# A change to a kernel

A Trainium2 kernel in raw Bass. Each change is traced through the code before it is run; then its result is given, and at the end why.

## The inputs

From the reference program:

~~~python
kernel_name = 'mk_prb_d1_jaxref_r2_97a8f7'
~~~

The reference program's inputs, by name, type and shape:

~~~text
L0_attn_x: float32 [1, 8192, 512]
L0_attn_W_zf: float32 [512, 256]
L0_attn_b_zf: float32 [256]
L0_attn_W_hf: float32 [512, 256]
L0_attn_b_hf: float32 [256]
L0_attn_W_zs: float32 [512, 256]
L0_attn_b_zs: float32 [256]
L0_attn_W_hs: float32 [512, 256]
L0_attn_b_hs: float32 [256]
L0_attn_W_g: float32 [512, 512]
L0_attn_b_g: float32 [512]
L0_ffn_Ws1: float32 [512, 256]
L0_ffn_Ws2: float32 [256, 512]
L0_ffn_W1: float32 [8, 512, 256]
L0_ffn_W2: float32 [8, 256, 512]
L0_ffn_Wr: float32 [512, 8]
~~~

## The kernel

This version passes the check below. Parts that the changes do not touch are left out, as marked.

~~~python
from contextlib import ExitStack
import concourse.bass as bass
from concourse import mybir
F32 = mybir.dt.float32
F32R = mybir.dt.float32r
I32 = mybir.dt.int32
ALU = mybir.AluOpType
ACT = mybir.ActivationFunctionType
AX_X = mybir.AxisListType.X
P = 128
TOK = 512
SB = TOK // P
EPS = 1e-5
def minlstm_gated_moe_kernel(
    nc, x, w_zf, b_zf, w_hf, b_hf, w_zs, b_zs, w_hs, b_hs, w_g, b_g, w_s1, w_s2, w_e1, w_e2, w_r, out
):
    _, S, D = x.shape
    DF = w_zf.shape[1]
    F = w_s1.shape[1]
    NE = w_r.shape[1]
    NT = S // TOK
    NB = S // P
    K = D // P
    KF = F // P
    assert 2 * DF == D and K == 4 and SB == 4 and KF == 2 and NT % 2 == 0 and S % TOK == 0
    Q = 32
    NQ = P // Q
    G = TOK // Q
    assert D == NQ * P and K == NQ
    NPJ = 6
    PU = 4 * K + KF
# ... lines 32 to 34 left out
    x_v = x.rearrange("a (b p) d -> p (a b) d", p=P)
    out_v = out.rearrange("a (b p) d -> p (a b) d", p=P)
    x_quad = x.rearrange("a (b r) (q j) -> q r (a b) j", r=Q, q=NQ)
    out_quad = out.rearrange("a (b r) (q j) -> q r (a b) j", r=Q, q=NQ)
    ctx = ExitStack()
    with ctx:
        def sb(name, shape, dt=F32):
            return ctx.enter_context(nc.sbuf_tensor(name, shape, dt))
        def sem(name):
            return ctx.enter_context(nc.semaphore(name))
        wz_hi, wz_lo = sb("wz_hi", [P, K, D], F32R), sb("wz_lo", [P, K, D], F32R)
        wh_hi, wh_lo = sb("wh_hi", [P, K, D], F32R), sb("wh_lo", [P, K, D], F32R)
        wg_hi, wg_lo = sb("wg_hi", [P, K, D], F32R), sb("wg_lo", [P, K, D], F32R)
        w1_hi, w1_lo = sb("w1_hi", [P, K, F], F32R), sb("w1_lo", [P, K, F], F32R)
        w2_hi, w2_lo = sb("w2_hi", [P, KF, D], F32R), sb("w2_lo", [P, KF, D], F32R)
# ... lines 50 to 64 stand in the diff
        a = sb("a", [P, 2, TOK])
        zh = sb("zh", [P, 2, TOK])
        h = sb("h", [P, K, TOK])
        h_hi, h_lo = sb("h_hi", [P, K, TOK], F32R), sb("h_lo", [P, K, TOK], F32R)
        gate = sb("gate", [P, K, TOK])
        relu = sb("relu", [P, KF, TOK])
# ... lines 71 to 76 stand in the diff
        fb_relu_out = relu[:, 0, 0:F]
        w1_in = fb_hid
        bias = sb("bias", [P, 3 * K])
        bias_rows, bias_cols = sb("bias_rows", [Q, 2, Q]), sb("bias_cols", [Q, 2 * Q])
        neg_bz = sb("neg_bz", [P, K])
        ident = sb("ident", [P, P])
# ... lines 83 to 88 left out
        fb_gap, fb_is_one = sb("fb_gap", [P, SB]), sb("fb_is_one", [P, SB])
        fb_prob = sb("fb_prob", [P, SB, NE])
        flag = sb("flag", [1, 1], I32)
# ... lines 92 to 100 stand in the diff
        ident_zeroed, ident_ready, const_ready = sem("ident_zeroed"), sem("ident_ready"), sem("const_ready")
# ... lines 102 to 108 stand in the diff
        products_done = sem("products_done")
        z_a_ready, zh_ready, scan_done = sem("z_a_ready"), sem("zh_ready"), sem("scan_done")
        h_hi_ready, h_lo_ready = sem("h_hi_ready"), sem("h_lo_ready")
        relu_ready, hid_ready = sem("relu_ready"), sem("hid_ready")
# ... lines 113 to 118 stand in the diff
        OUT = [12, 14, 16, 17]
        FFN1_DONE = FFN1 + KF
        def pj_bank(u):
            return pj[u % NPJ]
        def reached(eng, semaphore, value):
            if not (isinstance(value, int) and value <= 0):
                eng.wait_ge(semaphore, value)
# ... lines 126 to 131 left out
        fb_loaded, fb_xn_ready, fb_turned, fb_xT_ready = (
            sem(n) for n in ("fb_loaded", "fb_xn_ready", "fb_turned", "fb_xT_ready"))
        fb_w_loaded, fb_hid_done, fb_relu, fb_hid_ready = (
            sem(n) for n in ("fb_w_loaded", "fb_hid_done", "fb_relu", "fb_hid_ready"))
        fb_hid_turned, fb_hidT_ready, fb_y_done, fb_y_added = (
            sem(n) for n in ("fb_hid_turned", "fb_hidT_ready", "fb_y_done", "fb_y_added"))
        fb_routed, fb_route = sem("fb_routed"), sem("fb_route")
# ... lines 139 to 204 stand in the diff
                        sp.wait_ge(fb_y_done, (t * NE + e) * SB + 1)
                        sp.dma_start(fb_w1, w_e1[bass.ds(e, 1), :, :].rearrange("a (k p) f -> p (a k) f", p=P)).then_inc(fb_w_loaded, 16)
# ... lines 207 to 213 stand in the diff
            pool.memset(minus_half[:, :], -0.5).then_inc(const_ready, 1)
            pool.memset(ones[:, :], 1.0).then_inc(const_ready, 1)
            pool.wait_ge(ident_zeroed, 1)
            pool.affine_select(out=ident[:, :], in_=ident[:, :], compare_op=ALU.not_equal, fill=1.0,
# ... lines 218 to 220 left out
            for part, b, row in ((0, b_zf, 0), (0, b_zs, 8), (0, b_hf, 16), (0, b_hs, 24), (1, b_g, 0)):
                n = b.shape[0] // Q
                pool.dma_start(bias_rows[row:row + n, part, :], b.rearrange("(n c) -> n c", c=Q)).then_inc(bias_loaded, 16)
# ... lines 224 to 296 stand in the diff
                    act.activation(relu[:, f, :], pj_bank(FFN1 + f)[:, :], ACT.Relu).then_inc(relu_ready, 1)
                    if f == 0:
# ... lines 299 to 312 stand in the diff
            tiles(act, one_tile)
        @block.vector
        def _(dve):
            def ln_stats(t):
                reached(dve, x_loaded, 16 * t)
                reached(dve, mean_var_ready, SB * t)
                for s in range(SB):
                    dve.bn_stats(stats[:, s, :], x_tok[:, s, :]).then_inc(stats_ready, 1)
# ... lines 321 to 327 stand in the diff
                dve.wait_ge(mean_var_ready, SB * t + SB)
# ... lines 329 to 352 stand in the diff
                                  ALU.subtract).then_inc(hid_lo_ready, 1)
            def routing_bound():
                wr_i = wr_in[:, :, :].rearrange("p k (i a) -> p k i a", a=1).to_broadcast([P, K, NE, NE])
                wr_j = wr_in[:, :, :].rearrange("p k (a j) -> p k a j", a=1).to_broadcast([P, K, NE, NE])
                dve.wait_ge(w_loaded["r"], 16)
                dve.tensor_tensor(pair[:, :, :, 0:NE], wr_i, wr_j, ALU.subtract).then_inc(bound_step, 1)
# ... lines 359 to 364 left out
            def routing_flag():
# ... lines 366 to 368 left out
                dve.tensor_scalar(safe[:, :], far[:, :], SAFE_DIST, None, ALU.is_lt).then_inc(bound_step, 1)
                dve.wait_ge(bound_step, 6)
                dve.tensor_scalar(flag[:, :], safe[:, :], -1.0, 1.0, ALU.mult, ALU.add).then_inc(flag_ready, 1)
            def lo_part(t, c):
                dve.wait_ge(h_hi_ready, K * t + c + 1)
                dve.tensor_tensor(h_lo[:, c, :], h[:, c, :], h_hi[:, c, :].bitcast(F32),
# ... lines 375 to 381 stand in the diff
                    dve.scalar_tensor_tensor(zh[:, c % 2, :], pj_bank(Z_H + 2 * c + 1)[:, :], bias[:, K + c:K + c + 1],
                                             z[:, c % 2, :], ALU.add, ALU.mult).then_inc(zh_ready, 1)
                    if c:
                        lo_part(t, c - 1)
                    elif not last:
# ... lines 387 to 392 left out
                    if c == 0 and not last:
                        ln_stats_done(t + 1)
                    dve.tensor_tensor_scan(h[:, c, :], a[:, c % 2, :], zh[:, c % 2, :],
                                           0.0 if first else h[:, c, TOK - 1:TOK],
                                           ALU.mult, ALU.add).then_inc(scan_done, 1)
# ... lines 398 to 417 stand in the diff
                    if m == 0:
                        reached(dve, y_stored, 16 * NQ * t)
# ... lines 420 to 438 stand in the diff
                gated(1)
                next_x((3,), (1,))
                plus_ffn(0)
                gated(2)
# ... lines 443 to 448 left out
                gated(3)
                next_x((), (3,))
                plus_ffn(2)
                turn_y(2)
                plus_ffn(3)
# ... lines 454 to 491 stand in the diff
            with dve.If(routed > 0):
                prob_flat = fb_prob[:, :, :].rearrange("p s e -> p (s e)")
                mean_rstd_flat = mean_rstd_all[:, :, :].rearrange("p b v -> p (b v)")
                dve.sem_inc(fb_y_added, 1)
# ... lines 496 to 502 stand in the diff
                        dve.wait_ge(fb_turned, t * K + k + 1)
                        dve.tensor_copy(fb_xT[:, k, :], pj[k][:, :]).then_inc(fb_xT_ready, 1)
                    dve.wait_ge(fb_routed, t + 1)
                    dve.tensor_copy(fb_logits[:, :, :], tp[0][:, 0:SB * NE].rearrange("p (s e) -> p s e", e=NE)).then_inc(fb_route, 1)
# ... lines 507 to 535 left out
        def _(pe):
            def three(dst, pairs, hook=None):
                for i, (s_hi, s_lo, m_hi, m_lo) in enumerate(pairs):
                    if hook:
                        hook(i)
                    for j, (st, mv) in enumerate(((s_hi, m_hi), (s_lo, m_hi), (s_hi, m_lo))):
                        end = i == len(pairs) - 1 and j == 2
                        mm = pe.matmul(dst, st, mv, start=(i == 0 and j == 0), stop=end)
                return mm
# ... lines 545 to 557 stand in the diff
                            reached(pe, gate_ready, K * t - {1: 1, 3: 0}[u])
                        elif u == 6:
                            pe.wait_ge(z_a_ready, 2 * (K * t) + 2)
# ... lines 561 to 579 stand in the diff
                if last:
                    pe.wait_ge(bound_step, 4)
# ... lines 582 to 599 stand in the diff
                gate_product(1)
                pe.wait_ge(z_a_ready, 2 * (K * t + 3) + 2)
                pe.wait_ge(hid_lo_ready, KF * t + KF)
                out_product(0)
                pe.wait_ge(zh_ready, K * t + 4)
                gate_product(2)
                pe.wait_ge(hid_ready, KF * t + 1)
                out_product(1)
                pe.wait_ge(hid_ready, KF * t + 2)
                gate_product(3)
                pe.wait_ge(gate_ready, K * t + 1)
                out_product(2)
# ... lines 612 to 636 stand in the diff
                        for k in range(K):
                            mm = pe.matmul(tp[0][:, s * NE:(s + 1) * NE], fb_xT[:, k, s * P:(s + 1) * P], wr_in[:, k, :],
                                           start=(k == 0), stop=(k == K - 1))
                    mm.then_inc(fb_routed, 1)
                    with pe.Fori(0, NE) as e:
                        pe.wait_ge(fb_y_added, (t * NE + e) * SB + 1)
                        pe.wait_ge(fb_w_loaded, (t * NE + e + 1) * 32)
                        for s in range(SB):
                            for k in range(K):
                                mm = pe.matmul(pj[s][:, 0:F], fb_xT[:, k, s * P:(s + 1) * P], fb_w1[:, k, :],
# ... lines 647 to 649 left out
                        for f in range(KF):
                            for s in range(SB):
                                mm = pe.transpose(tp[f][:, s * P:(s + 1) * P], fb_hid[:, s, f * P:(f + 1) * P], ident[:, :])
                            mm.then_inc(fb_hid_turned, 1)
                        pe.wait_ge(fb_hidT_ready, (t * NE + e + 1) * KF)
                        for s in range(SB):
                            for f in range(KF):
                                mm = pe.matmul(pj[s][:, :], fb_hidT[:, f, s * P:(s + 1) * P], fb_w2[:, f, :],
# ... lines 658 to 681 left out
~~~

## The check

Each version is built for the chip and then run in the instruction-level simulator with its race detector on. The run must end, and the outputs must be finite and agree with the reference within bounds. A version can fail by a data race, a semaphore race, a deadlock, NaN or inf, wrong values, a read of memory that it has not written, or a refusal by the build. The simulator fills memory that was never written with NaN and refuses most reads of bytes that still belong to an earlier tile.

## Change 1, to the kernel above

~~~diff
--- before.py
+++ after.py
@@ -50,15 +50,14 @@
         wz_in, w2_in = sb("wz_in", [P, K, D])[:, :, :], sb("w2_in", [P, KF, D])[:, :, :]
         wr_in = sb("wr_in", [P, K, NE])
         x_tok = sb("x_tok", [P, SB, D])
-        x_q = sb("x_q", [P, 2, G, P])
-        xn = sb("xn", [P, G, P])
-        xn_tok = xn[:, :, :].rearrange("p (s a) b -> p s (a b)", s=SB)
+        x_q = sb("x_q", [P, G, P])
+        xn_q = sb("xn_q", [P, G, P])
+        xn_0 = xn_q[:, :, :].rearrange("p (s a) b -> p s (a b)", s=SB)
         xT = sb("xT", [P, K, TOK])
         stats = sb("stats", [P, SB, 6])
         mean_rstd = sb("mean_rstd", [P, SB, 2])
         var_eps = sb("var_eps", [P, SB])
         minus_half = sb("minus_half", [P, SB])
-        mean_rstd_q = sb("mean_rstd_q", [P, G, 2])
         mean_rstd_all = sb("mean_rstd_all", [P, NB, 2])
         xT_hi, xT_lo = sb("xT_hi", [P, K, TOK], F32R), sb("xT_lo", [P, K, TOK], F32R)
         z = sb("z", [P, 2, TOK])
@@ -71,6 +70,7 @@
         hid = sb("hid", [P, KF, TOK])
         hidT_hi, hidT_lo = sb("hidT_hi", [P, KF, TOK], F32R), sb("hidT_lo", [P, KF, TOK], F32R)
         y = sb("y", [P, G, P])
+        yT_half = sb("yT_half", [P, 2, G // 2, Q])
         wg_in = gate[:, :, :]
         wh_in = y[:, :, :].rearrange("p (k a) b -> p k (a b)", k=K)
         fb_hid = hid[:, :, :].rearrange("p a (s f) -> p (a s) f", f=F)
@@ -92,9 +92,9 @@
         pj = [ctx.enter_context(nc.psum_tensor(f"pj{i}", [P, TOK], F32)) for i in range(NPJ)]
         tp = [ctx.enter_context(nc.psum_tensor(f"tp{i}", [P, TOK], F32)) for i in range(KF)]
         x0_loaded = [sem(f"x0_loaded{s}") for s in range(SB)]
-        x_loaded, xq_loaded = sem("x_loaded"), [sem(f"xq_loaded{i}") for i in range(2)]
+        x_loaded, xn_moved, xq_loaded = sem("x_loaded"), sem("xn_moved"), sem("xq_loaded")
         bias_loaded = sem("bias_loaded")
-        W = ["zf", "hf", "zs", "hs", "w1", "g", "w2", "r"]
+        W = ["z", "h", "w1", "g", "w2", "r"]
         w_loaded = {n: sem(f"w_loaded_{n}") for n in W}
         w_hi = {n: sem(f"w_hi_{n}") for n in W}
         w_ready = {n: sem(f"w_ready_{n}") for n in W}
@@ -102,7 +102,7 @@
         neg_bz_ready = sem("neg_bz_ready")
         bias_zeroed, bias_turned, bias_spread = sem("bias_zeroed"), sem("bias_turned"), sem("bias_spread")
         stats_ready, mean_var_ready, var_eps_ready = sem("stats_ready"), sem("mean_var_ready"), sem("var_eps_ready")
-        rstd_ready, ln_kept, spread_ready = sem("rstd_ready"), sem("ln_kept"), sem("spread_ready")
+        rstd_ready, ln_kept = sem("rstd_ready"), sem("ln_kept")
         xn_ready, xT_ready, xT_hi_ready, xT_lo_ready = (
             sem(n) for n in ("xn_ready", "xT_ready", "xT_hi_ready", "xT_lo_ready"))
         hid_hi_ready, hid_lo_ready = sem("hid_hi_ready"), sem("hid_lo_ready")
@@ -113,6 +113,7 @@
         gate_ready, gated_ready = sem("gate_ready"), sem("gated_ready")
         sum_ready, y_turned, y_ready, y_stored = (
             sem(n) for n in ("sum_ready", "y_turned", "y_ready", "y_stored"))
+        out_turned, plus_x_ready = sem("out_turned"), sem("plus_x_ready")
         bound_step, dist_summed, flag_ready = sem("bound_step"), sem("dist_summed"), sem("flag_ready")
         Z_H, FFN1 = 0, 2 * K
         GATE = [10, 11, 13, 15]
@@ -139,66 +140,84 @@
         fb_w1, fb_w2 = wz_in[:, :, 0:F], w2_in[:, :, :]
         fb_xT, fb_hidT = h, zh
         fb_y = y[:, :, :].rearrange("p (s a) b -> p s (a b)", s=SB)
-        def xT_turned(t, k):
-            return pj[k + 1][:, :] if isinstance(t, int) and t == 0 else xT[:, k, :]
         def load_rows(eng, dst, w, semaphore):
             rows = w.rearrange("(q j r) f -> q r j f", q=NQ, j=K)
             for q in range(NQ):
                 eng.dma_start(dst[q * Q:(q + 1) * Q, :, :], rows[q]).then_inc(semaphore, 16)
-        def in_order(w, q):
-            return w[:, :, :].rearrange("p k (m q c) -> p k m q c", m=K, q=NQ)[:, :, :, q, :]
-        def loaded(w_in, q):
-            return w_in.rearrange("p k (q m c) -> p k m q c", m=K, q=NQ)[:, :, :, q, :]
-        FAST, SLOW, ALL = (0, 1), (2, 3), (0, 1, 2, 3)
+        def columns(w, k, m):
+            return w[:, k, m * P:(m + 1) * P]
+        def loaded(w_in, m):
+            return w_in.rearrange("p k (q m c) -> p k m q c", m=K, q=NQ)[:, :, m, :, :]
+        def chunk(w, m):
+            return w[:, :, m * P:(m + 1) * P].rearrange("p k (q c) -> p k q c", q=NQ)
+        W_IN = {"z": (wz_in, wz_hi, wz_lo), "h": (wh_in, wh_hi, wh_lo), "g": (wg_in, wg_hi, wg_lo),
+                "w2": (w2_in, w2_hi, w2_lo)}
         def feats(m):
             return slice(m * Q, (m + 1) * Q)
-        def spread(eng, copy, t):
-            eng.wait_ge(rstd_ready, t + SB)
-            reached(eng, xn_ready, G * t)
-            dst = mean_rstd_q[:, :, :].rearrange("p (s i) v -> p i s v", i=NQ)
-            for i in range(NQ):
-                for q in range(NQ):
-                    copy(dst[q * Q:(q + 1) * Q, i, :, :], mean_rstd[i * Q:(i + 1) * Q, :, :]).then_inc(spread_ready, 1)
+        def out_order(last):
+            return ((10, 11, 12, 13), tuple(range(14, 14 + 2 * K))) if last else (GATE, OUT)
+        def last_bank(half, m):
+            return (tp[0], tp[1], pj_bank(GATE[2]), pj_bank(GATE[3]))[m] if half else pj_bank(OUT[m])
         block = ctx.enter_context(nc.Block())
         @block.sync
         def _(sp):
-            def load_quad(t, parity):
+            def load_quad(t):
                 for q in range(NQ):
-                    sp.dma_start(x_q[q * Q:(q + 1) * Q, parity, :, :],
-                                 x_quad[q, :, bass.ts(t, G), :]).then_inc(xq_loaded[parity], 16)
-            for s in range(SB):
-                sp.dma_start(x_tok[:, s, :], x_v[:, s, :]).then_inc(x0_loaded[s], 16)
-            load_rows(sp, wz_in[:, :, 0:DF], w_zf, w_loaded["zf"])
-            load_rows(sp, wz_in[:, :, DF:D], w_zs, w_loaded["zs"])
-            sp.wait_ge(xn_ready, G)
-            sp.dma_start(x_tok[:, :, :], x_v[:, SB:2 * SB, :]).then_inc(x_loaded, 16)
-            load_rows(sp, w1_in, w_s1, w_loaded["w1"])
-            load_rows(sp, wg_in, w_g, w_loaded["g"])
-            sp.dma_start(w2_in, w_s2.rearrange("(k p) f -> p k f", p=P)).then_inc(w_loaded["w2"], 16)
-            sp.dma_start(wr_in[:, :, :], w_r.rearrange("(k p) e -> p k e", p=P)).then_inc(w_loaded["r"], 16)
-            load_quad(1, 1)
-            load_quad(0, 0)
+                    sp.dma_start(x_q[q * Q:(q + 1) * Q, :, :], x_quad[q, :, bass.ts(t, G), :]).then_inc(xq_loaded, 16)
+            def move_xn(t):
+                sp.wait_ge(xn_ready, SB * t + SB)
+                sp.wait_ge(xT_ready, K * t)
+                xn_by_group = xn_q[:, :, :].rearrange("p (s i) j -> p s i j", i=NQ)
+                for q in range(NQ):
+                    for i in range(NQ):
+                        sp.dma_start(xn_by_group[q * Q:(q + 1) * Q, :, i, :],
+                                     x_tok[i * Q:(i + 1) * Q, :, q * P:(q + 1) * P]).then_inc(xn_moved, 16)
             def load_tok(t):
-                sp.wait_ge(stats_ready, SB * t)
+                sp.wait_ge(xn_moved, 16 * NQ * NQ * (t - 1))
                 sp.dma_start(x_tok[:, :, :], x_v[:, bass.ts(t, SB), :]).then_inc(x_loaded, 16)
             def store(t):
                 sp.wait_ge(y_ready, K * t + K)
                 for q in range(NQ):
                     sp.dma_start(out_quad[q, :, bass.ts(t, G), :],
                                  y[q * Q:(q + 1) * Q, :, :]).then_inc(y_stored, 16)
-            with sp.Fori(0, NT // 2 - 1) as i:
-                for parity in range(2):
-                    load_tok(2 * i + parity + 2)
-                    store(2 * i + parity)
-                    load_quad(2 * i + parity + 2, parity)
+            for s in range(SB - 1):
+                sp.dma_start(x_tok[:, s, :], x_v[:, s, :]).then_inc(x0_loaded[s], 16)
+            load_rows(sp, wz_in[:, :, 0:DF], w_zf, w_loaded["z"])
+            load_rows(sp, wz_in[:, :, DF:D], w_zs, w_loaded["z"])
+            sp.dma_start(x_tok[:, SB - 1, :], x_v[:, SB - 1, :]).then_inc(x0_loaded[SB - 1], 16)
+            load_rows(sp, wh_in[:, :, 0:DF], w_hf, w_loaded["h"])
+            load_rows(sp, wh_in[:, :, DF:D], w_hs, w_loaded["h"])
+            load_rows(sp, w1_in, w_s1, w_loaded["w1"])
+            sp.wait_ge(xn_ready, SB)
+            sp.dma_start(x_tok[:, :, :], x_v[:, SB:2 * SB, :]).then_inc(x_loaded, 16)
+            load_rows(sp, wg_in, w_g, w_loaded["g"])
+            sp.dma_start(w2_in, w_s2.rearrange("(k p) f -> p k f", p=P)).then_inc(w_loaded["w2"], 16)
+            sp.dma_start(wr_in[:, :, :], w_r.rearrange("(k p) e -> p k e", p=P)).then_inc(w_loaded["r"], 16)
+            load_quad(0)
+            move_xn(1)
+            load_tok(2)
+            with sp.Fori(1, NT - 2) as t:
+                store(t - 1)
+                load_quad(t)
+                move_xn(t + 1)
+                load_tok(t + 2)
+            store(NT - 3)
+            load_quad(NT - 2)
+            move_xn(NT - 1)
             store(NT - 2)
-            store(NT - 1)
+            load_quad(NT - 1)
+            for half in range(2):
+                sp.wait_ge(y_ready, K * (NT - 1) + (half + 1) * K)
+                for q in range(2):
+                    g = slice(half * (G // 2), (half + 1) * (G // 2))
+                    sp.dma_start(out_quad[q, :, (NT - 1) * G:NT * G, :][:, g, :],
+                                 y[q * Q:(q + 1) * Q, g, :]).then_inc(y_stored, 16)
             sp.wait_ge(flag_ready, 1)
             routed = sp.value_load(flag[0:1, 0:1])
-            sp.wait_ge(y_stored, 16 * NQ * NT)
+            sp.wait_ge(y_stored, 16 * NQ * (NT + 1))
             with sp.If(routed > 0):
                 with sp.Fori(0, NT) as t:
-                    sp.wait_ge(y_stored, t * 16 + 16 * NQ * NT)
+                    sp.wait_ge(y_stored, t * 16 + 16 * NQ * (NT + 1))
                     sp.dma_start(x_tok[:, :, :], x_v[:, bass.ts(t, SB), :]).then_inc(fb_loaded, 16)
                     sp.dma_start(fb_y, out_v[:, bass.ts(t, SB), :]).then_inc(fb_loaded, 16)
                     with sp.Fori(0, NE) as e:
@@ -207,7 +226,7 @@
                         sp.dma_start(fb_w2, w_e2[bass.ds(e, 1), :, :].rearrange("a (k p) f -> p (a k) f", p=P)).then_inc(fb_w_loaded, 16)
                     sp.wait_ge(fb_y_added, (t + 1) * (NE * SB) + 1)
                     sp.dma_start(out_v[:, bass.ts(t, SB), :], fb_y).then_inc(y_stored, 16)
-                sp.wait_ge(y_stored, 16 * NQ * NT + 16 * NT)
+                sp.wait_ge(y_stored, 16 * NQ * (NT + 1) + 16 * NT)
         @block.gpsimd
         def _(pool):
             pool.memset(ident[:, :], 0.0).then_inc(ident_zeroed, 1)
@@ -224,73 +243,71 @@
             def inverse_std(t):
                 pool.wait_ge(var_eps_ready, t + SB)
                 pool.tensor_tensor(mean_rstd[:, :, 1], var_eps[:, :], minus_half[:, :], ALU.pow).then_inc(rstd_ready, 1)
-            def split_lo(n, lo, full, hi):
-                pool.wait_ge(w_hi[n], 1)
-                pool.tensor_tensor(lo, full, hi.bitcast(F32), ALU.subtract).then_inc(w_ready[n], 1)
-            def split_lo_quarters(n, lo, full, hi, quarters):
-                for i, q in enumerate(quarters):
-                    pool.wait_ge(w_hi[n], i + 1)
-                    pool.tensor_tensor(in_order(lo, q), loaded(full, q), in_order(hi, q).bitcast(F32),
-                                       ALU.subtract).then_inc(w_ready[n], 1)
             pool.wait_ge(const_ready, 2)
             for s in range(SB):
                 pool.wait_ge(var_eps_ready, s + 1)
                 pool.tensor_tensor(mean_rstd[:, s, 1:2], var_eps[:, s:s + 1], minus_half[:, s:s + 1],
                                    ALU.pow).then_inc(rstd_ready, 1)
-            split_lo_quarters("zf", wz_lo, wz_in, wz_hi, FAST)
-            split_lo_quarters("hf", wh_lo, wh_in, wh_hi, FAST)
+            pool.wait_ge(bias_turned, 1)
+            by_kind = bias_cols[:, 0:3 * K * NQ].rearrange("c (v q m) -> c v q m", v=3, q=NQ)
+            for q in range(NQ):
+                pool.tensor_copy(bias[q * Q:(q + 1) * Q, :].rearrange("c (v m) -> c v m", v=3),
+                                 by_kind[:, :, q, :]).then_inc(bias_spread, 1)
+            pool.wait_ge(bias_spread, NQ)
+            pool.tensor_scalar(neg_bz[:, :], bias[:, 0:K], -1.0, None, ALU.mult).then_inc(neg_bz_ready, 1)
             inverse_std(1)
-            split_lo("w1", w1_lo[:, :, 0:F], w1_in[:, :, :], w1_hi[:, :, 0:F])
-            split_lo_quarters("g", wg_lo, wg_in, wg_hi, ALL)
-            split_lo_quarters("w2", w2_lo, w2_in, w2_hi, ALL)
             with pool.Fori(2, NT) as t:
                 inverse_std(t)
         @block.scalar
         def _(act):
             act.preload_act_table(ACT.Sigmoid)
-            def split_hi(n, hi, full, loads):
+            def split_hi(n, m, loads=NQ):
+                full, hi, _ = W_IN[n]
                 act.wait_ge(w_loaded[n], 16 * loads)
-                act.activation(hi, full, ACT.Copy).then_inc(w_hi[n], 1)
-            def split_hi_quarters(n, hi, full, quarters, loads=NQ):
-                act.wait_ge(w_loaded[n], 16 * loads)
-                for q in quarters:
-                    act.activation(in_order(hi, q), loaded(full, q), ACT.Copy).then_inc(w_hi[n], 1)
+                act.activation(chunk(hi, m), loaded(full, m), ACT.Copy).then_inc(w_hi[n], 1)
             def xT_hi_part(t, k):
                 act.wait_ge(xT_ready, K * t + k + 1)
                 reached(act, products_done, PU * t - PU + FFN1_DONE)
-                act.activation(xT_hi[:, k, :], xT_turned(t, k), ACT.Copy).then_inc(xT_hi_ready, 1)
+                act.activation(xT_hi[:, k, :], xT[:, k, :], ACT.Copy).then_inc(xT_hi_ready, 1)
+            def x0T_hi_part(s):
+                act.wait_ge(xT_ready, s + 1)
+                act.activation(xT_hi[:, :, s * P:(s + 1) * P], pj[s + 1][:, :].rearrange("p (k r) -> p k r", k=K),
+                               ACT.Copy).then_inc(xT_hi_ready, 1)
             def hid_hi_part(t, f):
                 act.wait_ge(hid_ready, KF * t + f + 1)
                 act.activation(hidT_hi[:, f, :], hid[:, f, :], ACT.Copy).then_inc(hid_hi_ready, 1)
-            load_rows(act, wh_in[:, :, 0:DF], w_hf, w_loaded["hf"])
-            load_rows(act, wh_in[:, :, DF:D], w_hs, w_loaded["hs"])
-            split_hi_quarters("zf", wz_hi, wz_in, FAST)
-            split_hi_quarters("zs", wz_hi, wz_in, SLOW)
-            xT_hi_part(0, 0)
-            xT_hi_part(0, 1)
-            split_hi_quarters("hf", wh_hi, wh_in, FAST)
-            xT_hi_part(0, 2)
-            xT_hi_part(0, 3)
-            split_hi_quarters("hs", wh_hi, wh_in, SLOW)
+            x0T_hi_part(0)
+            x0T_hi_part(1)
+            split_hi("z", 0, loads=2 * NQ)
+            split_hi("h", 0, loads=2 * NQ)
+            x0T_hi_part(2)
+            x0T_hi_part(3)
+            split_hi("z", 1, loads=2 * NQ)
+            split_hi("h", 1, loads=2 * NQ)
             def one_tile(t, parity, last=False):
+                first = isinstance(t, int) and t == 0
+                gate_order, _ = out_order(last)
                 for c in range(K):
                     act.wait_ge(products_done, PU * t + 2 * c + 1)
                     reached(act, scan_done, K * t + c - 1)
-                    if isinstance(t, int) and t == 0 and c == 0:
+                    if first and c == 0:
                         act.wait_ge(neg_bz_ready, 1)
                     u = pj_bank(Z_H + 2 * c)
                     act.activation(z[:, c % 2, :], u[:, :], ACT.Sigmoid, bias=bias[:, c:c + 1]).then_inc(z_a_ready, 1)
                     act.activation(a[:, c % 2, :], u[:, :], ACT.Sigmoid, bias=neg_bz[:, c:c + 1], scale=-1.0).then_inc(z_a_ready, 1)
                     if c:
                         hi_part(t, c - 1)
-                    if isinstance(t, int) and t == 0 and c == 0:
-                        split_hi("w1", w1_hi[:, :, 0:F], w1_in[:, :, :], loads=NQ)
-                    if isinstance(t, int) and t == 0 and c == 1:
-                        split_hi_quarters("g", wg_hi, wg_in, ALL)
-                    if isinstance(t, int) and t == 0 and c == 2:
-                        split_hi_quarters("w2", w2_hi, w2_in, ALL, loads=1)
-                    if c == 1 and not last:
-                        spread(act, lambda out_, in_: act.activation(out_, in_, ACT.Copy), t + 1)
+                    if first and c < 2:
+                        split_hi("z", c + 2, loads=2 * NQ)
+                        split_hi("h", c + 2, loads=2 * NQ)
+                    if first and c == 2:
+                        act.wait_ge(w_loaded["w1"], 16 * NQ)
+                        for f in range(KF):
+                            cols = slice(f * P, (f + 1) * P)
+                            act.activation(w1_hi[:, :, cols], w1_in[:, :, cols], ACT.Copy).then_inc(w_hi["w1"], 1)
+                    if first and c == 3:
+                        for m in range(K):
+                            split_hi("g", m)
                 for f in range(KF):
                     act.wait_ge(products_done, PU * t + FFN1 + f + 1)
                     reached(act, hid_ready, KF * t - KF + f + 1)
@@ -299,14 +316,26 @@
                         hi_part(t, K - 1)
                 for f in range(KF):
                     hid_hi_part(t, f)
+                if first:
+                    for m in range(K):
+                        split_hi("w2", m, loads=1)
                 for m in range(K):
-                    act.wait_ge(products_done, PU * t + GATE[m] + 1)
+                    act.wait_ge(products_done, PU * t + gate_order[m] + 1)
                     if m == 0:
                         reached(act, y_turned, K * t)
+                    if first and m == 0:
+                        act.wait_ge(w_ready["g"], K)
                     act.activation(gate[:, m, :], pj_bank(GATE[m])[:, :], ACT.Sigmoid,
                                    bias=bias[:, 2 * K + m:2 * K + m + 1]).then_inc(gate_ready, 1)
                     if not last:
                         xT_hi_part(t + 1, m)
+                if last:
+                    for half in range(2):
+                        act.wait_ge(y_ready, K * t + (half + 1) * K)
+                        for q in range(2, NQ):
+                            g = slice(half * (G // 2), (half + 1) * (G // 2))
+                            act.dma_start(out_quad[q, :, (NT - 1) * G:NT * G, :][:, g, :],
+                                          y[q * Q:(q + 1) * Q, g, :]).then_inc(y_stored, 16)
             def hi_part(t, c):
                 act.wait_ge(scan_done, K * t + c + 1)
                 act.activation(h_hi[:, c, :], h[:, c, :], ACT.Copy).then_inc(h_hi_ready, 1)
@@ -321,7 +350,7 @@
             def ln_stats_done(t):
                 dve.wait_ge(stats_ready, SB * t + SB)
                 reached(dve, ln_kept, t)
-                reached(dve, spread_ready, NQ * NQ * (t - 1))
+                reached(dve, xn_ready, SB * t)
             def ln_mean_var(t):
                 for s in range(SB):
                     dve.bn_aggr(mean_rstd[:, s, :], stats[:, s, :]).then_inc(mean_var_ready, 1)
@@ -329,24 +358,49 @@
                 dve.tensor_scalar(var_eps[:, :], mean_rstd[:, :, 1], EPS, None, ALU.add).then_inc(var_eps_ready, 1)
             def keep_mean_rstd(t):
                 dve.tensor_copy(mean_rstd_all[:, bass.ts(t, SB), :], mean_rstd[:, :, :]).then_inc(ln_kept, 1)
-            def ln_apply(t, parity, groups):
-                dve.wait_ge(xq_loaded[parity], 8 * NQ * (t - parity) + 16 * NQ)
-                dve.wait_ge(spread_ready, NQ * NQ * t)
-                reached(dve, xT_ready, K * t)
-                if groups[0] == 0:
-                    keep_mean_rstd(t)
-                for g in groups:
-                    dve.tensor_scalar(xn[:, g, :], x_q[:, parity, g, :], mean_rstd_q[:, g, 0:1],
-                                      mean_rstd_q[:, g, 1:2], ALU.subtract, ALU.mult).then_inc(xn_ready, 1)
+            def ln_apply(t):
+                dve.wait_ge(rstd_ready, t + SB)
+                keep_mean_rstd(t)
+                for s in range(SB):
+                    dve.tensor_scalar(x_tok[:, s, :], x_tok[:, s, :], mean_rstd[:, s, 0:1], mean_rstd[:, s, 1:2],
+                                      ALU.subtract, ALU.mult).then_inc(xn_ready, 1)
             def turn_x(t, j):
-                dve.wait_ge(xn_ready, G * t + G)
+                dve.wait_ge(xn_moved, 16 * NQ * NQ * t)
                 reached(dve, xT_lo_ready, K * t - K + j + 1)
                 dve.transpose(xT[:, j, :].rearrange("p (g r) -> p g r", r=Q),
-                              xn[:, :, feats(j)]).then_inc(xT_ready, 1)
+                              xn_q[:, :, feats(j)]).then_inc(xT_ready, 1)
             def xT_lo_part(t, k):
                 dve.wait_ge(xT_hi_ready, K * t + k + 1)
-                dve.tensor_tensor(xT_lo[:, k, :], xT_turned(t, k), xT_hi[:, k, :].bitcast(F32),
+                dve.tensor_tensor(xT_lo[:, k, :], xT[:, k, :], xT_hi[:, k, :].bitcast(F32),
                                   ALU.subtract).then_inc(xT_lo_ready, 1)
+            def x0_stats(s):
+                dve.wait_ge(x0_loaded[s], 16)
+                dve.bn_stats(stats[:, s, :], x_tok[:, s, :]).then_inc(stats_ready, 1)
+                dve.wait_ge(stats_ready, s + 1)
+                dve.bn_aggr(mean_rstd[:, s, :], stats[:, s, :]).then_inc(mean_var_ready, 1)
+                dve.wait_ge(mean_var_ready, s + 1)
+                dve.tensor_scalar(var_eps[:, s:s + 1], mean_rstd[:, s, 1:2], EPS, None, ALU.add).then_inc(var_eps_ready, 1)
+            def x0_apply(s):
+                dve.wait_ge(rstd_ready, s + 1)
+                dve.tensor_scalar(xn_0[:, s, :].rearrange("p (k q c) -> p q k c", k=K, q=NQ),
+                                  x_tok[:, s, :].rearrange("p (q k c) -> p q k c", k=K, q=NQ),
+                                  mean_rstd[:, s, 0:1], mean_rstd[:, s, 1:2],
+                                  ALU.subtract, ALU.mult).then_inc(xn_ready, 1)
+            def x0T_lo_part(s):
+                dve.wait_ge(xT_hi_ready, s + 1)
+                tok = slice(s * P, (s + 1) * P)
+                dve.tensor_tensor(xT_lo[:, :, tok], pj[s + 1][:, :].rearrange("p (k r) -> p k r", k=K),
+                                  xT_hi[:, :, tok].bitcast(F32), ALU.subtract).then_inc(xT_lo_ready, 1)
+            def split_lo(n, m):
+                full, hi, lo = W_IN[n]
+                dve.wait_ge(w_hi[n], m + 1)
+                dve.tensor_tensor(chunk(lo, m), loaded(full, m), chunk(hi, m).bitcast(F32),
+                                  ALU.subtract).then_inc(w_ready[n], 1)
+            def split_lo_w1(f):
+                cols = slice(f * P, (f + 1) * P)
+                dve.wait_ge(w_hi["w1"], f + 1)
+                dve.tensor_tensor(w1_lo[:, :, cols], w1_in[:, :, cols], w1_hi[:, :, cols].bitcast(F32),
+                                  ALU.subtract).then_inc(w_ready["w1"], 1)
             def hid_lo_part(t, f):
                 dve.wait_ge(hid_hi_ready, KF * t + f + 1)
                 dve.tensor_tensor(hidT_lo[:, f, :], hid[:, f, :], hidT_hi[:, f, :].bitcast(F32),
@@ -375,7 +429,12 @@
                                   ALU.subtract).then_inc(h_lo_ready, 1)
             def one_tile(t, parity, last=False):
                 first = isinstance(t, int) and t == 0
+                _, out_index = out_order(last)
                 for c in range(K):
+                    if first and c < 3:
+                        split_lo("z", c + 1)
+                    if first and c == 3:
+                        split_lo_w1(0)
                     dve.wait_ge(z_a_ready, 2 * (K * t + c) + 1)
                     dve.wait_ge(products_done, PU * t + 2 * c + 2)
                     reached(dve, scan_done, K * t + c - 1)
@@ -398,20 +457,31 @@
                     if not last:
                         if c == 0:
                             ln_mean_var(t + 1)
-                        if c >= 2:
-                            ln_apply(t + 1, 1 - parity, range((c - 2) * G // 2, (c - 1) * G // 2))
+                        if c == 1:
+                            ln_apply(t + 1)
+                    if first and c < 3:
+                        split_lo("h", c + 1)
+                    if first and c == 3:
+                        split_lo_w1(1)
+                        split_lo("g", 0)
+                        split_lo("g", 1)
+                if first:
+                    dve.wait_ge(w_ready["w1"], KF)
                 for f in range(KF):
                     dve.wait_ge(relu_ready, KF * t + f + 1)
                     dve.tensor_tensor(hid[:, f, :], pj_bank(FFN1 + f)[:, :], relu[:, f, :], ALU.mult).then_inc(hid_ready, 1)
                     if f == 0:
                         lo_part(t, K - 1)
+                if first:
+                    split_lo("g", 2)
+                    split_lo("g", 3)
                 if last:
                     routing_flag()
                 def gated(m):
                     dve.wait_ge(gate_ready, K * t + m + 1)
                     dve.tensor_tensor(gate[:, m, :], gate[:, m, :], h[:, m, :], ALU.mult).then_inc(gated_ready, 1)
                 def plus_ffn(m):
-                    dve.wait_ge(products_done, PU * t + OUT[m] + 1)
+                    dve.wait_ge(products_done, PU * t + out_index[m] + 1)
                     dve.wait_ge(gated_ready, K * t + m + 1)
                     dve.tensor_tensor(gate[:, m, :], pj_bank(OUT[m])[:, :], gate[:, m, :], ALU.add).then_inc(sum_ready, 1)
                 def turn_y(m):
@@ -420,19 +490,48 @@
                     dve.wait_ge(sum_ready, K * t + m + 1)
                     dve.transpose(y[:, :, feats(m)], gate[:, m, :].rearrange("p (g r) -> p g r", r=Q)).then_inc(y_turned, 1)
                 def plus_x(m):
-                    if first and m == 0:
-                        dve.wait_ge(xq_loaded[0], 16 * NQ)
+                    if m == 0:
+                        dve.wait_ge(xq_loaded, 16 * NQ * (t + 1))
                     dve.wait_ge(y_turned, K * t + m + 1)
-                    dve.tensor_tensor(y[:, :, feats(m)], y[:, :, feats(m)], x_q[:, parity, :, feats(m)], ALU.add).then_inc(y_ready, 1)
+                    dve.tensor_tensor(y[:, :, feats(m)], y[:, :, feats(m)], x_q[:, :, feats(m)], ALU.add).then_inc(y_ready, 1)
                 def next_x(turns, split):
                     if not last:
                         for j in turns:
                             turn_x(t + 1, j)
                         for k in split:
                             xT_lo_part(t + 1, k)
+                def turn_half(m, half):
+                    g = slice(half * (G // 2), (half + 1) * (G // 2))
+                    tok = slice(half * (TOK // 2), (half + 1) * (TOK // 2))
+                    dve.wait_ge(products_done, PU * t + out_index[half * K + m] + 1)
+                    dve.transpose(yT_half[:, m % 2, :, :],
+                                  last_bank(half, m)[:, tok].rearrange("p (g r) -> p g r", r=Q)).then_inc(out_turned, 1)
+                    dve.wait_ge(out_turned, half * K + m + 1)
+                    dve.tensor_tensor(y[:, g, feats(m)], y[:, g, feats(m)], yT_half[:, m % 2, :, :], ALU.add).then_inc(y_ready, 1)
+                if last:
+                    for f in range(KF):
+                        hid_lo_part(t, f)
+                    for m in range(K):
+                        gated(m)
+                        dve.wait_ge(gated_ready, K * t + m + 1)
+                        if m == 0:
+                            dve.wait_ge(y_stored, 16 * NQ * t)
+                        dve.transpose(y[:, :, feats(m)], gate[:, m, :].rearrange("p (g r) -> p g r", r=Q)).then_inc(y_turned, 1)
+                        if m == 0:
+                            dve.wait_ge(xq_loaded, 16 * NQ * (t + 1))
+                        dve.wait_ge(y_turned, K * t + m + 1)
+                        dve.tensor_tensor(y[:, :, feats(m)], y[:, :, feats(m)], x_q[:, :, feats(m)], ALU.add).then_inc(plus_x_ready, 1)
+                    dve.wait_ge(plus_x_ready, K)
+                    for half in range(2):
+                        for m in range(K):
+                            turn_half(m, half)
+                    return
                 next_x((0,), ())
                 for f in range(KF):
                     hid_lo_part(t, f)
+                if first:
+                    for m in range(K):
+                        split_lo("w2", m)
                 next_x((1,), ())
                 gated(0)
                 next_x((2,), (0,))
@@ -454,38 +553,23 @@
                 plus_x(2)
                 turn_y(3)
                 plus_x(3)
-            def split_lo_quarters(n, lo, full, hi, quarters):
-                for i, q in enumerate(quarters):
-                    dve.wait_ge(w_hi[n], i + 1)
-                    dve.tensor_tensor(in_order(lo, q), loaded(full, q), in_order(hi, q).bitcast(F32),
-                                      ALU.subtract).then_inc(w_ready[n], 1)
-            for s in range(SB):
-                dve.wait_ge(x0_loaded[s], 16)
-                dve.bn_stats(stats[:, s, :], x_tok[:, s, :]).then_inc(stats_ready, 1)
-                dve.wait_ge(stats_ready, s + 1)
-                dve.bn_aggr(mean_rstd[:, s, :], stats[:, s, :]).then_inc(mean_var_ready, 1)
-                dve.wait_ge(mean_var_ready, s + 1)
-                dve.tensor_scalar(var_eps[:, s:s + 1], mean_rstd[:, s, 1:2], EPS, None, ALU.add).then_inc(var_eps_ready, 1)
-            for s in range(SB):
-                dve.wait_ge(rstd_ready, s + 1)
-                dve.tensor_scalar(xn_tok[:, s, :].rearrange("p (k q c) -> p q k c", k=K, q=NQ),
-                                  x_tok[:, s, :].rearrange("p (q k c) -> p q k c", k=K, q=NQ),
-                                  mean_rstd[:, s, 0:1], mean_rstd[:, s, 1:2],
-                                  ALU.subtract, ALU.mult).then_inc(xn_ready, G // SB)
-            keep_mean_rstd(0)
-            split_lo_quarters("zs", wz_lo, wz_in, wz_hi, SLOW)
-            for k in range(K):
-                xT_lo_part(0, k)
-            split_lo_quarters("hs", wh_lo, wh_in, wh_hi, SLOW)
+            x0_stats(0)
+            x0_stats(1)
+            x0_apply(0)
+            x0_stats(2)
+            x0_apply(1)
+            x0T_lo_part(0)
+            x0T_lo_part(1)
+            split_lo("z", 0)
+            x0_stats(3)
+            x0_apply(2)
+            split_lo("h", 0)
+            x0_apply(3)
             dve.wait_ge(bias_loaded, 16 * 5)
             dve.transpose(bias_cols[:, :], bias_rows[:, :, :].rearrange("r a c -> r (a c)")).then_inc(bias_turned, 1)
-            dve.wait_ge(bias_turned, 1)
-            by_kind = bias_cols[:, 0:3 * K * NQ].rearrange("c (v q m) -> c v q m", v=3, q=NQ)
-            for q in range(NQ):
-                dve.tensor_copy(bias[q * Q:(q + 1) * Q, :].rearrange("c (v m) -> c v m", v=3),
-                                by_kind[:, :, q, :]).then_inc(bias_spread, 1)
-            dve.wait_ge(bias_spread, NQ)
-            dve.tensor_scalar(neg_bz[:, :], bias[:, 0:K], -1.0, None, ALU.mult).then_inc(neg_bz_ready, 1)
+            x0T_lo_part(2)
+            x0T_lo_part(3)
+            keep_mean_rstd(0)
             tiles(dve, one_tile)
             dve.wait_ge(flag_ready, 1)
             routed = dve.value_load(flag[0:1, 0:1])
@@ -496,7 +580,7 @@
                 with dve.Fori(0, NT) as t:
                     dve.wait_ge(fb_loaded, (t + 1) * 32)
                     for s in range(SB):
-                        dve.tensor_scalar(xn_tok[:, s, :], x_tok[:, s, :], mean_rstd_flat[:, bass.ds(t * (2 * SB) + 2 * s, 1)],
+                        dve.tensor_scalar(xn_0[:, s, :], x_tok[:, s, :], mean_rstd_flat[:, bass.ds(t * (2 * SB) + 2 * s, 1)],
                                           mean_rstd_flat[:, bass.ds(t * (2 * SB) + 2 * s + 1, 1)],
                                           ALU.subtract, ALU.mult).then_inc(fb_xn_ready, 1)
                     for k in range(K):
@@ -545,13 +629,13 @@
             def keep_busy(n):
                 for _ in range(n):
                     pe.transpose(tp[0][:, 0:P], ident[:, :], ident[:, :])
-            def columns(w, k, m):
-                return w[:, k, m * P:(m + 1) * P]
             def one_tile(t, parity, last=False):
                 first = isinstance(t, int) and t == 0
                 for c in range(K):
-                    for kind, (whi, wlo) in enumerate(((wz_hi, wz_lo), (wh_hi, wh_lo))):
+                    for kind, (n, whi, wlo) in enumerate((("z", wz_hi, wz_lo), ("h", wh_hi, wh_lo))):
                         u = 2 * c + kind
+                        if first and c == 0:
+                            continue
                         if u in (0, 2, 4, 5):
                             reached(pe, sum_ready, K * t - {0: 3, 2: 2, 4: 1, 5: 0}[u])
                         elif u in (1, 3):
@@ -561,19 +645,29 @@
                         else:
                             pe.wait_ge(zh_ready, K * t + 1)
                         if first:
-                            for half in "fs":
-                                pe.wait_ge(w_ready["zh"[kind] + half], 2)
+                            pe.wait_ge(w_ready[n], c + 1)
                         three(pj_bank(u)[:, :],
                               [(columns(whi, k, c), columns(wlo, k, c), xT_hi[:, k, :], xT_lo[:, k, :]) for k in range(K)],
                               (lambda k: pe.wait_ge(xT_lo_ready, K * t + k + 1)) if u == 0 else None,
                               ).then_inc(products_done, 1)
+                    if first and c == 0:
+                        for half in range(2):
+                            tok = slice(half * (TOK // 2), (half + 1) * (TOK // 2))
+                            pe.wait_ge(xT_lo_ready, 2 * half + 2)
+                            for u, n, whi, wlo in ((0, "z", wz_hi, wz_lo), (1, "h", wh_hi, wh_lo)):
+                                pe.wait_ge(w_ready[n], 1)
+                                mm = three(pj_bank(u)[:, tok],
+                                           [(columns(whi, k, 0), columns(wlo, k, 0), xT_hi[:, k, tok], xT_lo[:, k, tok])
+                                            for k in range(K)])
+                                if half:
+                                    mm.then_inc(products_done, 1)
                 for f in range(KF):
                     if f == 0:
                         pe.wait_ge(z_a_ready, 2 * (K * t + 1) + 2)
                     else:
                         pe.wait_ge(zh_ready, K * t + 2)
                     if first:
-                        pe.wait_ge(w_ready["w1"], 1)
+                        pe.wait_ge(w_ready["w1"], f + 1)
                     three(pj_bank(FFN1 + f)[:, :],
                           [(columns(w1_hi, k, f), columns(w1_lo, k, f), xT_hi[:, k, :], xT_lo[:, k, :]) for k in range(K)],
                           ).then_inc(products_done, 1)
@@ -582,18 +676,39 @@
                     pe.wait_ge(const_ready, 2)
                     pe.matmul(tp[0][0:1, 0:NE * (NE + 1)], ones[:, :], dist[:, :], start=True, stop=True).then_inc(dist_summed, 1)
                 def gate_product(m):
-                    if first and m == 0:
-                        pe.wait_ge(w_ready["g"], NQ)
+                    if first:
+                        pe.wait_ge(w_ready["g"], m + 1)
                     three(pj_bank(GATE[m])[:, :],
                           [(columns(wg_hi, k, m), columns(wg_lo, k, m), h_hi[:, k, :], h_lo[:, k, :]) for k in range(K)],
                           (lambda k: pe.wait_ge(h_lo_ready, K * t + k + 1)) if m == 0 else None,
                           ).then_inc(products_done, 1)
-                def out_product(m):
-                    if first and m == 0:
-                        pe.wait_ge(w_ready["w2"], NQ)
-                    three(pj_bank(OUT[m])[:, :],
-                          [(columns(w2_hi, f, m), columns(w2_lo, f, m), hidT_hi[:, f, :], hidT_lo[:, f, :]) for f in range(KF)],
+                def out_product(m, bank=None, tok=slice(0, TOK)):
+                    bank = bank or pj_bank(OUT[m])
+                    if first:
+                        pe.wait_ge(w_ready["w2"], m + 1)
+                    three(bank[:, tok],
+                          [(columns(w2_hi, f, m), columns(w2_lo, f, m), hidT_hi[:, f, tok], hidT_lo[:, f, tok]) for f in range(KF)],
                           ).then_inc(products_done, 1)
+                if last:
+                    pe.wait_ge(z_a_ready, 2 * (K * t + 2) + 2)
+                    gate_product(0)
+                    pe.wait_ge(zh_ready, K * t + 3)
+                    gate_product(1)
+                    pe.wait_ge(zh_ready, K * t + 4)
+                    gate_product(2)
+                    pe.wait_ge(hid_ready, KF * t + 2)
+                    gate_product(3)
+                    pe.wait_ge(z_a_ready, 2 * (K * t + 3) + 2)
+                    pe.wait_ge(hid_lo_ready, KF * t + KF)
+                    for half in range(2):
+                        tok = slice(half * (TOK // 2), (half + 1) * (TOK // 2))
+                        for m in range(K):
+                            if m >= 2:
+                                pe.wait_ge(gate_ready, K * t + 2 * half + m - 1)
+                            elif half:
+                                pe.wait_ge(bound_step, 5)
+                            out_product(m, last_bank(half, m), tok)
+                    return
                 pe.wait_ge(z_a_ready, 2 * (K * t + 2) + 2)
                 gate_product(0)
                 pe.wait_ge(zh_ready, K * t + 3)
@@ -612,25 +727,24 @@
                 pe.wait_ge(gate_ready, K * t + 2)
                 out_product(3)
             pe.wait_ge(ident_ready, 1)
-            keep_busy(36)
+            keep_busy(28)
             for s in range(SB):
-                pe.wait_ge(xn_ready, (s + 1) * G // SB)
-                for j in range(K):
-                    mm = pe.transpose(pj[j + 1][:, s * P:(s + 1) * P], xn_tok[:, s, j * P:(j + 1) * P], ident[:, :])
-                    if s == SB - 1:
-                        mm.then_inc(xT_ready, 1)
-            keep_busy(10)
+                pe.wait_ge(xn_ready, s + 1)
+                for k in range(K):
+                    mm = pe.transpose(pj[s + 1][:, k * P:(k + 1) * P], xn_0[:, s, k * P:(k + 1) * P], ident[:, :])
+                mm.then_inc(xT_ready, 1)
+                keep_busy(6)
             tiles(pe, one_tile)
             pe.wait_ge(flag_ready, 1)
             routed = pe.value_load(flag[0:1, 0:1])
             with pe.If(routed > 0):
-                pe.wait_ge(sum_ready, K * NT)
+                pe.wait_ge(y_ready, K * (NT + 1))
                 pe.sem_inc(fb_y_done, 1)
                 with pe.Fori(0, NT) as t:
                     pe.wait_ge(fb_xn_ready, (t + 1) * SB)
                     for k in range(K):
                         for s in range(SB):
-                            mm = pe.transpose(pj[k][:, s * P:(s + 1) * P], xn_tok[:, s, k * P:(k + 1) * P], ident[:, :])
+                            mm = pe.transpose(pj[k][:, s * P:(s + 1) * P], xn_0[:, s, k * P:(k + 1) * P], ident[:, :])
                         mm.then_inc(fb_turned, 1)
                     pe.wait_ge(fb_xT_ready, (t + 1) * K)
                     for s in range(SB):
~~~

### Trace

1. The diff, hunk by hunk.
 - Buffers: `x_q` loses its parity, `xn` becomes `xn_q`, `mean_rstd_q` goes, `yT_half` [P,2,8,32] arrives.
 - Semaphores: one `xq_loaded`; new `xn_moved`, `out_turned`, `plus_x_ready`; z/h keys merged.
 - Helpers: `columns`, `chunk(w, m)`, `loaded(w_in, m)`, `out_order`, `last_bank`.
 - SP: `move_xn` copies SBUF to SBUF; new load order; last store in halves.
 - Pool: bias spread and `neg_bz` replace the weight splits.
 - ACT: tile-0 `x0T_hi_part`, per-chunk splits, half the last store.
 - DVE: in-place `ln_apply`, startup interleave, all lo splits, a separate last tile.
 - PE: tile-0 products 0 and 1 in token halves; last tile has 4 gate and 8 out products; startup transposes grouped by s.

2. Space. `x_q` falls from 16 KiB to 8 KiB per partition, `yT_half` adds 2 KiB, `mean_rstd_q` gives back 128 B. The total shrinks.

3. Layout of the move. `x_tok[i*Q:(i+1)*Q, :, q*P:(q+1)*P]` is [32,4,128], token s*128+i*32+r, feature q*128+j. It lands at partition q*32+r, group 4s+i, column j: the `x_quad` layout. Partitions come from dim 0 on both sides, as the Trainium skill's DMA page requires. `turn_x` then yields partition q*32+c, slot j, matching `load_rows`. Tile 0 writes column k*128+q*32+c from feature q*128+k*32+c, the same order after the PE transpose. `chunk` column m*128+q*32+c takes `loaded` column q*128+m*32+c, as the removed `in_order` did.

4. `x_tok` and `xn_q` lifetimes. Each `move_xn` makes 16 DMAs, so `xn_moved` rises by 256. `move_xn(1)` waits `xn_ready` 8 (4 from `x0_apply`, 4 from `ln_apply(1)`) and `xT_ready` 4 (PE's four startup increments), so PE has finished reading `xn_0`. `load_tok(2)` waits 256, so x_tok is overwritten only after the copy lands. Middle trip t=3: `store(2)`, `load_quad(3)`, `move_xn(4)` waits xn_ready 20 and xT_ready 16, `load_tok(5)` waits 1024 = 256*4. Last trip t=NT-3 ends with `load_tok(NT-1)`; the tail does `move_xn(NT-1)`. Every tile is covered once.
 Can increments of move t+1 satisfy a wait meant for move t? Move t+1 needs all four `turn_x(t, ...)` completed, each after its `xn_moved` wait, and SP has already waited in `load_tok(t+1)`. The question closes at `sp.wait_ge(xT_ready, K * t)`.

5. Statistics. `ln_apply(t)` waits `rstd_ready` t+4; Pool has given 4+t by then. It writes x_tok in place after `stats_ready` was waited in `ln_stats_done`. The next `bn_aggr` waits `xn_ready` 4t and `ln_kept` t, so the readers of `mean_rstd` are finished.

6. Single `x_q`. `load_quad(t)` follows `store(t-1)`, whose wait y_ready K*t proves that plus_x of tile t-1 is over. DVE waits 64*(t+1). For the last tile that is 64*NT, from `load_quad(NT-1)` after `store(NT-2)`, which needs nothing of the last tile. No cycle.

7. Startup, looking for a deadlock. DVE: stats 0, 1, apply 0, stats 2, apply 1, lo 0 (xT_hi_ready 1 from ACT, from xT_ready 1, from xn_ready 1), lo 1, split z0. ACT's z0 needs 128 on `w_loaded["z"]`; SP issues all eight loads with no wait. Then stats 3, apply 2, split h0 (eight h loads, also unblocked), apply 3. ACT parts 2 and 3 follow PE steps 2 and 3. Pool waits `bias_turned` after its rstd loop; DVE sends it before `tiles`.
 DVE now reads `bias` written by Pool with no direct wait. It waits `z_a_ready` 1; that ACT op waited `neg_bz_ready`, which Pool gave after `bias_spread` 4. Pool cores are not ordered with each other, and that same wait covers the read of `bias` for `neg_bz`.

8. Tile-0 splits. DVE c=0 needs w_hi z 2 and h 2, made before ACT's tiles. c=1 needs z 3 and h 3, from ACT's c=0. c=2 needs z 4 and h 4, from ACT's c=1 after `hi_part(t, 0)`, which needs scan 1 only. c=3 needs w1 1, from ACT's c=2. g needs ACT's c=3; its load waits only `xn_ready` 4. PE c=1 needs z 2, h 2, given in DVE's c=0. w2 follows `hid_hi_part` on ACT. No cycle.
 Aliases: `hid` over `w1_in` is guarded by `w_ready["w1"]` KF; `gate` over `wg_in` by ACT's wait for K; `y` over `wh_in` is written only after `sum_ready`, whose DVE add is issued after every h split.

9. PE halves in tile 0. Half 0 writes pj0 and pj1[:,0:256] after `xT_lo_ready` 2, so the readers of pj1 (s=0) are done. pj3 and pj4 may still be read, but they are other banks. Half 1 waits 4. Its start flag clears the whole bank's written bits, yet the Trainium skill's PSUM page says only bits are cleared, not data. Half 0's group is already complete, so its sums survive. Increments come only in half 1: products_done 1 then 2, as ACT and DVE expect.

10. Last tile's banks. Gates: pj4 after z_a of c=2, pj5 after zh 3, pj1 after zh 4, pj3 after hid 2. Outs, half 0: pj0 after z_a of c=3, pj2 after hid 2, pj4 and pj5 after gate_ready 1 and 2. Half 1: tp0 and tp1 after `bound_step` 5, pj1 and pj3 after gate_ready 3 and 4. Which DVE instruction makes step 5 is in left-out lines; the printed `safe` reads `far` and is followed by a wait for 6, consistent with 5 being the `tp[0]` reader. Products are 10..13 gates and 14..21 outs; DVE waits PU*t+15 to PU*t+22. They agree.

11. Last tile's DVE. Is `yT_half` slot 0 rewritten at m=2 while the m=0 add reads it? Between them stands `wait_ge(out_turned, half*K+2)`, the completion of the transpose issued after that add on a strict FIFO engine. The add into `y` follows `plus_x_ready` K. The DMAs of half 0 read groups 0:8 while DVE writes 8:16.

12. Final counts. y_ready = K*(NT-1)+8 = K*(NT+1), as PE's fallback waits. y_stored = 64*(NT-1)+8*16 = 64*(NT+1), as SP waits. DVE's wait for 64*(NT-1) comes before any last-tile store can be issued. In the fallback, `x_tok` is reloaded after DVE waited the last `xn_moved`, transitively through y_ready and y_stored.

13. Weighing. No count, layout or order fails. The riskiest new access is the SBUF copy into single-buffered `xn_q` beside the x_tok reload; it closes at `sp.wait_ge(xT_ready, K * t)` and `sp.wait_ge(xn_moved, 16 * NQ * NQ * (t - 1))`. The residual doubt is the unseen step 5 and the hidden `tiles`. The forecast is a pass.

Verdict before the run: it passes the check (chance of passing: 84 in 100).

### Result

The version passed the check. It also gave the right result on a Trainium2 chip.

## Why change 1 passed

A near version failed with a data race:

~~~text
PsumBankConflict: PSUM bank conflict (core 0): DVE READ(pj0) and the earlier PE WRITE(pj0) both use PSUM bank 0, partitions 0-31, and nothing orders them: the earlier instruction is PE instruction #3171 and engine DVE is only synchronized with PE instructions through #3147.
Prior Instruction I-2765 :  PE Matmult out=[dt.float32@pj0_set+256:[[512, 128], [1, 256]]] in=[dt.float32r@hidT_lo_set+768:[[1024, 128], [1, 256]], dt.float32r@w2_hi_set+512:[[1024, 128], [1, 128]]] start_tensor_calc=False stop_tensor_calc=True tile_size=(128, 128) tile_position=(0, 0)  update:S[products_done]++1
[cut]
~~~

From that version to this one (the hunks that bear on the fault; one other is left out):

~~~diff
--- before.py
+++ after.py
@@ -157,4 +157,6 @@
         def out_order(last):
             return ((10, 11, 12, 13), tuple(range(14, 14 + 2 * K))) if last else (GATE, OUT)
+        def last_bank(half, m):
+            return (tp[0], tp[1], pj_bank(GATE[2]), pj_bank(GATE[3]))[m] if half else pj_bank(OUT[m])
         block = ctx.enter_context(nc.Block())
         @block.sync
@@ -504,5 +506,5 @@
                     dve.wait_ge(products_done, PU * t + out_index[half * K + m] + 1)
                     dve.transpose(yT_half[:, m % 2, :, :],
-                                  pj_bank(OUT[m])[:, tok].rearrange("p (g r) -> p g r", r=Q)).then_inc(out_turned, 1)
+                                  last_bank(half, m)[:, tok].rearrange("p (g r) -> p g r", r=Q)).then_inc(out_turned, 1)
                     dve.wait_ge(out_turned, half * K + m + 1)
                     dve.tensor_tensor(y[:, g, feats(m)], y[:, g, feats(m)], yT_half[:, m % 2, :, :], ALU.add).then_inc(y_ready, 1)
@@ -681,8 +683,9 @@
                           (lambda k: pe.wait_ge(h_lo_ready, K * t + k + 1)) if m == 0 else None,
                           ).then_inc(products_done, 1)
-                def out_product(m, tok=slice(0, TOK)):
+                def out_product(m, bank=None, tok=slice(0, TOK)):
+                    bank = bank or pj_bank(OUT[m])
                     if first:
                         pe.wait_ge(w_ready["w2"], m + 1)
-                    three(pj_bank(OUT[m])[:, tok],
+                    three(bank[:, tok],
                           [(columns(w2_hi, f, m), columns(w2_lo, f, m), hidT_hi[:, f, tok], hidT_lo[:, f, tok]) for f in range(KF)],
                           ).then_inc(products_done, 1)
@@ -701,7 +704,9 @@
                         tok = slice(half * (TOK // 2), (half + 1) * (TOK // 2))
                         for m in range(K):
-                            if m >= 2 and half == 0:
-                                pe.wait_ge(gate_ready, K * t + m - 1)
-                            out_product(m, tok)
+                            if m >= 2:
+                                pe.wait_ge(gate_ready, K * t + 2 * half + m - 1)
+                            elif half:
+                                pe.wait_ge(bound_step, 5)
+                            out_product(m, last_bank(half, m), tok)
                     return
                 pe.wait_ge(z_a_ready, 2 * (K * t + 2) + 2)
~~~

The tightest place is the last tile's output products. PE writes token half 1 while DVE still transposes half 0 out of PSUM. `last_bank(half, m)` gives half 0 `pj_bank(OUT[m])`, that is pj0, pj2, pj4, pj5, and half 1 `tp[0]`, `tp[1]`, pj1, pj3, so no out bank serves both halves. Each half-1 bank has a wait ahead of it: `pe.wait_ge(bound_step, 5)` for the tp banks, and `gate_ready` K*t+3 and K*t+4 for the two gate banks whose Sigmoid reads must be over.

The near version used `pj_bank(OUT[m])` in both halves. Its message names a PE write at `pj0_set+256`, columns 256 to 511, against a DVE read of pj0, with DVE synchronized only through #3147 while the write is #3171. The DVE read is likely the half-0 transpose of m=0. The columns are disjoint, yet the bank and partitions are shared. The deciding rule is in the message and in the Trainium skill's PSUM page: two engines must be kept apart by bank and quadrant, not by address. DVE's `products_done` wait orders its read after the half-0 product only; nothing made PE wait for that read.

The trace in hindsight. The forecast was right. Step 10 decided it, with its list of distinct banks and waits; it did not say outright that half 1 must avoid the banks that half 0's transposes read.

Step 2 holds: the dropped parity saves 8192 bytes per partition and `mean_rstd_q` 128, `yT_half` costs 2*8*32*4 = 2048, so the total shrinks by 6272. 

Step 10 guessed which instruction gives `bound_step` 5, and step 13 leaned on the hidden `tiles`. The pass leaves no reported conflict on the tp banks or deadlock there. Pool's order for `bias` in step 7 rests on printed semaphores.

To carry over. When a product is split into token halves so that one engine drains the first while PE writes the second, check that the halves use different PSUM banks or that PE waits for the drain; disjoint columns of one bank and the same partitions are not enough.
